# A change to a kernel

A Trainium2 kernel in raw Bass. Each change is traced through the code before it is run; then its result is given, and at the end why.

## The inputs

The reference program's inputs, by name, type and shape:

~~~text
x: float32 [8, 512, 256]
ctx_1024: float32 [8, 1024, 256]
mask_BxSxS2_bk0: bool [8, 512, 1024]
L0_xattn_w_q: float32 [256, 256]
L0_xattn_w_k: float32 [256, 256]
L0_xattn_w_v: float32 [256, 256]
L0_xattn_w_o: float32 [256, 256]
L0_ffn_w_router: float32 [256]
L0_ffn_W_qkv: float32 [768, 256]
L0_ffn_W_out: float32 [256, 256]
L0_ffn_g1: float32 [256]
L0_ffn_g2: float32 [256]
L0_ffn_W1: float32 [682, 256]
L0_ffn_W2: float32 [682, 256]
L0_ffn_W3: float32 [256, 682]
~~~

## The kernel

This version passes the check below. Parts that the changes do not touch are left out, as marked.

~~~python
from contextlib import ExitStack
import concourse.bass as bass
from concourse import mybir
P = 128
B = 8
S = 512
SK = 1024
D = 256
H = 16
HD = D // H
HV = HD + 1
KC = D // P
QT = S // P
KT = SK // P
WORDS = SK // 4
M2 = 2
H8 = H // M2
# ... lines 18 to 20 left out
N_PAIR = 3
CAP = 128
DFF = 682
FT = 6
# ... lines 25 to 28 left out
F32 = mybir.dt.float32
BF16 = mybir.dt.bfloat16
U8 = mybir.dt.uint8
I32 = mybir.dt.int32
ALU = mybir.AluOpType
ACT = mybir.ActivationFunctionType
# ... lines 35 to 41 stand in the diff
           ("P", "V0", 4, True), ("P", "K10", 5, False), ("F", "spread", 6, False), ("P", "K11:0", 7, False), ("P", "K11:1", 8, False),
           ("P", "xT0", 9, False), ("P", "xT1", 10, False), ("F", "gather", 11, False), ("P", "V1", 12, False),
           ("F", "hidT", 13, False), ("F", "kq", 14, False), ("F", "v", 15, False),
           ("F", "fs", FS_STEP, False), ("P", "Q0:0", 17, False), ("P", "Q0:1", 18, False), ("F", "pv", 19, False),
           ("P", "V2", 20, False), ("F", "wout", 21, False), ("P", "V3", 22, False), ("F", "hid2T", 23, False),
           ("F", "u0", 24, False), ("F", "w0", 25, False), ("F", "u1", 26, False), ("F", "w1", 27, False),
           ("F", "down:0", 28, False), ("F", "down:1", 29, False), ("P", "Q1:0", 30, False), ("P", "Q1:1", 31, False)]
ACT_SLOT = [("P", "K00", 0), ("P", "K01", 1), ("P", "K10", 5), ("F", "spread", 6), ("P", "K11", 8), ("P", "xT0", 9),
            ("P", "xT1", 10), ("F", "hidT", 13), ("F", "v", 15), ("F", "fs", FS_STEP), ("P", "differ", 21),
            ("F", "hid2T", 23), ("F", "u0", 24), ("F", "u1", 26)]
DVE_ORDER = [("A", "norm3"), ("F", "wo0"), ("F", "wo1"), ("P", "V0"), ("F", "y"), ("P", "stats"), ("P", "xn"), ("F", "rank0"),
             ("N", "norm0"), ("F", "rank1"), ("F", "rank2"), ("F", "rank3"), ("F", "gather"), ("P", "V1"), ("F", "base"),
             ("F", "kq"), ("N", "norm1"), ("P", "Q0"), ("F", "pv"), ("P", "V2"), ("F", "wout"), ("P", "V3"),
             ("N", "norm2"), ("F", "u0"), ("F", "w0"), ("F", "u1"), ("F", "w1"), ("F", "down"), ("P", "Q1")]
PE_SLOT_0 = [("I", "valid", 0, False), ("I", "V0", 0, False), ("I", "V1", 1, False), ("I", "K10", 2, False),
             ("I", "V2", 3, False), ("I", "K11", 4, False), ("I", "V3", 5, False), ("I", "Q1", 6, False), ("P", "K00", 8, False), ("P", "K01", 9, False),
             ("P", "K10", 10, False), ("P", "K11", 11, False), ("P", "V0", 12, False), ("P", "V1", 13, False),
             ("P", "xT0", 15, False), ("P", "xT1", 17, False), ("P", "V2", 18, False), ("P", "Q0", 19, False),
             ("P", "V3", 21, False), ("P", "Q1", 23, False)]
ACT_SLOT_0 = [("I", "K10", 2), ("I", "K11", 4), ("P", "K00", 8), ("P", "K01", 9), ("P", "K10", 10), ("P", "K11", 11),
              ("P", "xT0", 15), ("P", "xT1", 17), ("P", "differ", 20)]
# ... lines 63 to 75 stand in the diff
              "pv", "wout", "hid2T", "u0", "w0", "u1", "w1", "down"]
ACT_FFN_MAX = ["spread", "hidT", "v", "exp0", "exp1", "pT0", "pT1", "pT2", "pT3", "hid2T", "u0", "u1"]
DVE_FFN_MAX = ["wo0", "wo1", "y", "rank0", "rank1", "rank2", "rank3", "gather", "base", "kq", "sc0", "sc1", "soft0", "sc2", "sc3", "soft1",
               "pv", "wout", "u0", "w0", "u1", "w1", "down"]
POOL_FFN_MAX = ["var", "rms0", "rms1", "add"]
def program(nc, io, out):
    with ExitStack() as top:
        sb = lambda name, shape, dt=F32: top.enter_context(nc.sbuf_tensor(name, shape, dt))
        sem = lambda name: top.enter_context(nc.semaphore(name))
        pair_bank = [top.enter_context(nc.psum_tensor(f"pair_bank{i}", [P, 2, 512], F32)) for i in range(N_PAIR)]
        o_bank = top.enter_context(nc.psum_tensor("o_bank", [P, 512], F32))
        m_bank = top.enter_context(nc.psum_tensor("m_bank", [P, 512], F32))
        bank = [pair_bank[i // 2][:, i % 2] for i in range(2 * N_PAIR)] + [o_bank[:], m_bank[:]]
        ident = sb("ident", [P, P])
        ones_col = sb("ones_col", [P, 1])
        iota_r = sb("iota_r", [P, CAP])
        before = sb("before", [P, QT, S], BF16)
        block_of = sb("block_of", [P, H8])
        parity = sb("parity", [P, 2])
        causal = sb("causal", [P, CAP])
        neg_half = sb("neg_half", [P, QT])
        wq, wk, wv = (sb(n, [P, KC, D]) for n in ("wq_sb", "wk_sb", "wv_sb"))
        wo = sb("wo", [P, KC, D])
        wqkv = sb("wqkv", [P, KC, 3 * D])
        wout = sb("wout", [P, KC, D])
        w1, w2 = (sb(n, [P, KC, FT * P]) for n in ("w1", "w2"))
        w3 = sb("w3", [P, FT, D])
        wr_b, g1_b, g2_b = (sb(n, [P, D]) for n in ("wr_b", "g1_b", "g2_b"))
        valid = sb("valid", [P, B, KT])
        all_valid = sb("all_valid", [P, KT])
        ctx_in = sb("ctx_in", [P, KC, SK])
# ... lines 107 to 109 left out
        k_sb = [sb(f"k_sb{i}", [P, M2, SK]) for i in range(2)]
        q_sb = [sb(f"q_sb{i}", [P, M2, 2, S]) for i in range(2)]
# ... lines 112 to 120 left out
        o_t = sb("o_t", [P, KC, S])
        inv_all = sb("inv_all", [P, B * G, S // 32])
        x1 = sb("x1", [P, QT, D])
# ... lines 124 to 127 left out
        base = sb("base", [P, QT, D])
        stats2 = sb("stats2", [P, QT, 6])
        mv2 = sb("mv2", [P, QT, 2])
        veps2, rstd2 = sb("veps2", [P, QT]), sb("rstd2", [P, QT])
        score, rank = sb("score", [P, QT]), sb("rank", [P, QT, 2])
        all_scores = sb("all_scores", [P, S])
        ties = [sb(f"ties{i}", [P, S]) for i in range(2)]
# ... lines 135 to 140 left out
        hid_t = sb("hid_t", [P, KC, CAP])
        hid2_t = sb("hid2_t", [P, KC, CAP])
        k_f = sb("k_f", [P, M2, CAP])
        q_f = sb("q_f", [P, M2, 2, CAP])
# ... lines 145 to 166 left out
        bank_free = [sem(f"bank_free{i}") for i in range(8)]
        done = {n: sem(f"{n}_done") for n in (
            "K", "V", "xT", "Q", "wo", "spread", "gather", "hidT", "kq", "v", "sc", "pT", "pv", "wout", "hid2T", "u",
            "w", "down", "flag")}
        s_ready, s_free = [sem(f"s_ready{i}") for i in range(N_PAIR)], [sem(f"s_free{i}") for i in range(N_PAIR)]
        o_ready, o_free, o_t_ready = sem("o_ready"), sem("o_free"), sem("o_t_ready")
        xres_in, x1_free = sem("xres_in"), sem("x1_free")
        var2_ready, rstd2_ready = sem("var2_ready"), sem("rstd2_ready")
        score_ready, all_ready, sel_ready, added, add_done = (
            sem("score_ready"), sem("all_ready"), sem("sel_ready"), sem("added"), sem("add_done"))
        ms_ready, rms_ready, hid_ready, hidT_sb = sem("ms_ready"), sem("rms_ready"), sem("hid_ready"), sem("hidT_sb")
        v_s_ready, kq_sb, pf_ready, pf_causal = sem("v_s_ready"), sem("kq_sb"), sem("pf_ready"), sem("pf_causal")
# ... lines 179 to 181 left out
        base_ready, base_stored, checks_ready = sem("base_ready"), sem("base_stored"), sem("checks_ready")
# ... lines 183 to 191 left out
        def load_residual(sp, b):
            sp.wait_ge(x1_free, 1)
            sp.sem_inc(x1_free, -1)
            sp.dma_start(x1[:], io["x"][b].rearrange("(t p) d -> p t d", p=P)).then_inc(xres_in, 16)
# ... lines 196 to 199 left out
        def store(sp, b):
            sp.wait_ge(base_ready, 1)
            sp.sem_inc(base_ready, -1)
            sp.dma_start(out[b].rearrange("(t p) d -> p t d", p=P), base[:]).then_inc(base_stored, 16)
# ... lines 204 to 208 left out
        def product(dst, pairs, begins=True, ends=True):
            for n, (a, c) in enumerate(pairs):
                for j in strips:
                    last = nc.tensor.matmul(dst[j], a[:, j], c, start=(begins and n == 0),
                                            stop=(ends and n == len(pairs) - 1))
            return last
        def share(part, n):
            return range(n) if part is None else range(part * n // 2, (part + 1) * n // 2)
        def spare_products(n, dst):
            for k in range(n):
                last = nc.tensor.matmul(dst, before[:, 0, 0:P], before[:, 1], start=True, stop=True)
            return last
        def take_bank(pe, i):
            pe.wait_ge(bank_free[i], 1)
            pe.sem_inc(bank_free[i], -1)
            return bank[i]
        def pe_project(pe, stage, i, part=None):
            if stage[0] == "K":
# ... lines 227 to 230 left out
                dst = bank[i] if part == 1 else take_bank(pe, i)
                last = product(dst, [(wk[:, c, m * P:(m + 1) * P], ctx_in[:, c, half * 512:(half + 1) * 512])
                                     for c in share(part, KC)], part != 1, part != 0)
                if part != 0:
                    last.then_inc(done["K"], 1)
            elif stage[0] == "V":
                n = int(stage[1])
                dst = take_bank(pe, i)
                for e in range(2):
                    t = 2 * n + e
                    last = product(dst[:, e * D:(e + 1) * D],
                                   [(ctx_in[:, c, t * P:(t + 1) * P], wv[:, c, :]) for c in range(KC)])
                last.then_inc(done["V"], 1)
            elif stage[0:2] == "xT":
# ... lines 245 to 248 left out
                dst = take_bank(pe, i)
                transposes(dst, [xn[:, t, c * P:(c + 1) * P] for t in range(QT)]).then_inc(done["xT"], 1)
            elif stage[0] == "Q":
                m = int(stage[1])
                if m == 0 and part != 1:
                    pe.wait_ge(xT_sb, 2)
                    pe.sem_inc(xT_sb, -2)
                dst = bank[i] if part == 1 else take_bank(pe, i)
                last = product(dst, [(wq[:, c, m * P:(m + 1) * P], xn_t[:, c]) for c in share(part, KC)], part != 1, part != 0)
# ... lines 258 to 264 stand in the diff
                    pe.sem_inc(o_t_ready, -2)
                dst = take_bank(pe, i)
                for e in range(2):
                    t = 2 * pr + e
                    last = product(dst[:, e * D:(e + 1) * D], [(o_t[:, m, t * P:(t + 1) * P], wo[:, m]) for m in range(M2)])
                last.then_inc(done["wo"], 1)
            elif stage == "spread":
                pe.wait_ge(score_ready, 1)
                pe.sem_inc(score_ready, -1)
                dst = take_bank(pe, i)
                transposes(dst, [score[:, t:t + 1].broadcast_to([P, P]) for t in range(QT)]).then_inc(done["spread"], 1)
            elif stage == "gather":
                pe.wait_ge(sel_ready, 1)
                pe.sem_inc(sel_ready, -1)
                dst = take_bank(pe, i)
                product(dst[:, 0:D + 1], [(sel[:, t], y_tok[:, t]) for t in range(QT)]).then_inc(done["gather"], 1)
            elif stage == "hidT":
                pe.wait_ge(hid_ready, 1)
# ... lines 283 to 288 stand in the diff
                dst = take_bank(pe, i)
                for n, first in enumerate((D, D + P, 0, P)):
                    last = product(dst[:, n * CAP:(n + 1) * CAP],
                                   [(wqkv[:, c, first:first + P], hid_t[:, c]) for c in range(KC)])
                last.then_inc(done["kq"], 1)
            elif stage == "v":
                dst = take_bank(pe, i)
                product(dst[:, 0:D], [(hid_t[:, c], wqkv[:, c, 2 * D:3 * D]) for c in range(KC)]).then_inc(done["v"], 1)
            elif stage == "pv":
# ... lines 298 to 301 left out
                dst = take_bank(pe, i)
                for g in range(G):
                    m, par = g // 2, g % 2
                    for r in range(HG):
                        h = H8 * m + 2 * r + par
                        last = nc.tensor.matmul(dst[32 * r:32 * r + 32, g * CAP:(g + 1) * CAP], v_s[:, HV * h:HV * h + 32], p_head(h),
                                                start=True, stop=True)
                last.then_inc(done["pv"], 1)
            elif stage == "wout":
                pe.wait_ge(os_ready, 1)
                pe.sem_inc(os_ready, -1)
                dst = take_bank(pe, i)
                product(dst[:, 0:D], [(os_t[:, m], wout[:, m]) for m in range(M2)]).then_inc(done["wout"], 1)
            elif stage == "hid2T":
                pe.wait_ge(hid2_ready, 1)
                pe.sem_inc(hid2_ready, -1)
                dst = take_bank(pe, i)
                transposes(dst, [x_res[:, c * P:(c + 1) * P] for c in range(KC)]).then_inc(done["hid2T"], 1)
            elif stage in ("u0", "u1", "w0", "w1"):
                r = int(stage[1])
                if stage == "u0":
                    pe.wait_ge(hid2T_sb, 1)
                    pe.sem_inc(hid2T_sb, -1)
                w = w1 if stage[0] == "u" else w2
                dst = take_bank(pe, i)
                for f in range(3):
                    last = product(dst[:, f * P:(f + 1) * P],
                                   [(w[:, c, (3 * r + f) * P:(3 * r + f + 1) * P], hid2_t[:, c]) for c in range(KC)])
# ... lines 330 to 337 left out
            elif stage == "flag":
# ... lines 339 to 341 left out
                nc.tensor.matmul(bank[i][0:1, 0:3], ones_col[:], checks[:], start=True, stop=True).then_inc(done["flag"], 1)
# ... lines 343 to 345 left out
        def query_tile(b, s, r):
            m, par = s // KT // 2, s // KT % 2
            return q_sb[b % 2][32 * r:32 * r + 32, m, par, :]
        def ring(b, s, e, after=0):
            n = STEPS * b + s + max(b - 1, 0) + (b > 0 and s > FS_STEP) + after
            return (2 * n + e) % N_PAIR
        def pe_ffn_scores(pe, b, s):
            pe.wait_ge(kq_sb, 1)
            pe.sem_inc(kq_sb, -1)
# ... lines 355 to 404 left out
        def act_project(act, stage, b, i):
            if stage[0] == "K":
# ... lines 407 to 409 left out
                nc.scalar.activation(k_sb[b % 2][:, m, half * 512:(half + 1) * 512], bank[i], ACT.Copy
                                     ).then_inc(bank_free[i], 1)
                act.drain().then_inc(k_sb_ready, 1)
            elif stage[0:2] == "xT":
# ... lines 414 to 416 left out
                nc.scalar.activation(xn_t[:, c], bank[i], ACT.Copy).then_inc(bank_free[i], 1)
# ... lines 418 to 423 left out
        def act_ffn(act, stage, i):
            if stage == "spread":
                act.wait_ge(done["spread"], 1)
                act.sem_inc(done["spread"], -1)
                nc.scalar.activation(all_scores[:], bank[i], ACT.Copy).then_inc(bank_free[i], 1)
                act.drain().then_inc(all_ready, 1)
            elif stage == "hidT":
                act.wait_ge(done["hidT"], 1)
                act.sem_inc(done["hidT"], -1)
                nc.scalar.activation(hid_t[:], bank[i][:, 0:D].rearrange("p (c k) -> p c k", c=KC), ACT.Copy
                                     ).then_inc(bank_free[i], 1)
                act.drain().then_inc(hidT_sb, 1)
            elif stage == "v":
                act.wait_ge(done["v"], 1)
                act.sem_inc(done["v"], -1)
                nc.scalar.activation(by_head(v_s[:])[:, :, 0:HD], bank[i][:, 0:D].rearrange("p (h d) -> p h d", h=H), ACT.Copy
                                     ).then_inc(bank_free[i], 1)
                act.drain().then_inc(v_s_ready, 1)
            elif stage == "hid2T":
                act.wait_ge(done["hid2T"], 1)
                act.sem_inc(done["hid2T"], -1)
                nc.scalar.activation(hid2_t[:], bank[i][:, 0:D].rearrange("p (c k) -> p c k", c=KC), ACT.Copy
                                     ).then_inc(bank_free[i], 1)
                act.drain().then_inc(hid2T_sb, 1)
            elif stage in ("u0", "u1"):
# ... lines 449 to 453 left out
                nc.scalar.activation(half_tanh[r][:], bank[i][:, 0:3 * P], ACT.Tanh, scale=0.5).then_inc(tanh_ready, 1)
# ... lines 455 to 463 left out
        def dve_norm(dve, b, g):
            m, par = g // 2, g % 2
            dve.wait_ge(o_ready, 1)
            dve.sem_inc(o_ready, -1)
            nc.vector.transpose(o_blk[:], o_bank[:]).then_inc(o_free, 1)
# ... lines 469 to 474 left out
            if par == 1:
                dve.drain()
                nc.vector.transpose(o_t[:, m], o_nrm[:]).then_inc(o_t_ready, 1)
        def dve_project(dve, stage, b, i, ok, general=False):
            if stage == "stats":
# ... lines 480 to 484 left out
                for t in range(QT):
                    nc.vector.bn_aggr(mv[:, t], stats[:, t])
                dve.drain().then_inc(var_ready, 1)
            elif stage == "xn":
                dve.wait_ge(rstd_ready, 1)
                dve.sem_inc(rstd_ready, -1)
                if general:
                    nc.vector.tensor_tensor(rstd[:], rstd[:], has_key[:], ALU.mult)
                    dve.drain()
                for t in range(QT):
                    nc.vector.tensor_scalar(xn[:, t], x_in[:, t], mv[:, t, 0:1], rstd[:, t:t + 1],
                                            ALU.subtract, ALU.mult)
                dve.drain().then_inc(xn_ready, 1)
                dve.drain().then_inc(x_free, 1)
            elif stage[0] == "V":
# ... lines 500 to 505 left out
                for e in range(2):
                    t = 2 * n + e
                    last = nc.vector.tensor_scalar(by_head(va[b % 2][:, t])[:, :, 0:HD],
                                                   bank[i][:, e * D:(e + 1) * D].rearrange("p (h d) -> p h d", h=H),
                                                   ok[:, t:t + 1], None, ALU.mult)
                last.then_inc(bank_free[i], 1)
# ... lines 512 to 514 left out
            elif stage[0] == "Q":
# ... lines 516 to 518 left out
                for par in range(2):
                    last = nc.vector.tensor_scalar(q_sb[b % 2][:, m, par], bank[i], parity[:, par:par + 1], None, ALU.mult)
                last.then_inc(bank_free[i], 1)
                dve.drain().then_inc(q_sb_ready, 1)
        def square_sum(dve, src, col):
            nc.vector.scalar_tensor_tensor(out=squares[:], in0=src, scalar=1.0, in1=src, op0=ALU.mult, op1=ALU.mult,
                                           accum_out=ms[:, col:col + 1])
            dve.drain().then_inc(ms_ready, 1)
# ... lines 527 to 533 stand in the diff
                    dve.sem_inc(xres_in, -16)
                dve.wait_ge(done["wo"], 1)
                dve.sem_inc(done["wo"], -1)
                nc.vector.tensor_tensor(x1[:, 2 * pr:2 * pr + 2], x1[:, 2 * pr:2 * pr + 2],
                                        bank[i].rearrange("p (t d) -> p t d", t=2), ALU.add).then_inc(bank_free[i], 1)
                dve.drain()
                for t in (2 * pr, 2 * pr + 1):
                    nc.vector.bn_stats(stats2[:, t], x1[:, t])
                if pr == 1:
                    dve.drain()
                    for t in range(QT):
                        nc.vector.bn_aggr(mv2[:, t], stats2[:, t])
                    dve.drain().then_inc(var2_ready, 1)
            elif stage == "y":
                dve.wait_ge(rstd2_ready, 1)
                dve.sem_inc(rstd2_ready, -1)
                for t in range(QT):
                    nc.vector.tensor_scalar(y[:, t], x1[:, t], mv2[:, t, 0:1], rstd2[:, t:t + 1], ALU.subtract, ALU.mult)
                dve.drain()
                for t in range(QT):
                    unused = ties[t // 2][:, (t % 2) * D:(t % 2 + 1) * D]
                    nc.vector.scalar_tensor_tensor(out=unused, in0=y[:, t], scalar=1.0, in1=wr_b[:], op0=ALU.mult,
                                                   op1=ALU.mult, accum_out=score[:, t:t + 1])
# ... lines 557 to 570 stand in the diff
                    select(t - 1)
                if t == QT - 1:
# ... lines 573 to 578 stand in the diff
                nc.vector.tensor_copy(x_sel[:], bank[i][:, 0:D])
                dve.drain()
                square_sum(dve, x_sel[:], 0)
                dve.wait_ge(add_done, 1)
                dve.sem_inc(add_done, -1)
                nc.vector.tensor_scalar(row_of[:], bank[i][:, D:D + 1], float(S - 1), first_row[:], ALU.min, ALU.add
                                        ).then_inc(bank_free[i], 1)
                dve.drain()
                nc.vector.tensor_scalar(first_row[:], first_row[:], float(S), None, ALU.add)
                dve.wait_ge(rms_ready, 1)
                dve.sem_inc(rms_ready, -1)
                nc.vector.scalar_tensor_tensor(out=hid[:], in0=x_sel[:], scalar=ms[:, 0:1], in1=g1_b[:],
                                               op0=ALU.mult, op1=ALU.mult).then_inc(hid_ready, 1)
            elif stage == "base":
# ... lines 593 to 598 stand in the diff
                nc.vector.tensor_copy(k_f[:], bank[i][:, 0:D].rearrange("p (m k) -> p m k", m=M2))
                for par in range(2):
                    last = nc.vector.tensor_scalar(q_f[:, :, par], bank[i][:, D:2 * D].rearrange("p (m k) -> p m k", m=M2),
                                                   parity[:, par:par + 1], None, ALU.mult)
                last.then_inc(bank_free[i], 1)
                dve.drain().then_inc(kq_sb, 1)
            elif stage == "pv":
                dve.wait_ge(done["pv"], 1)
                dve.sem_inc(done["pv"], -1)
                nc.vector.transpose(o_blk[:], bank[i]).then_inc(bank_free[i], 1)
# ... lines 609 to 611 left out
                sums = o_blk[:].rearrange("p (m a c r) -> p m a c r", m=M2, a=2, r=32)
                inv = inv_f[:, b].rearrange("p (m a c) -> p m a c", m=M2, a=2)
                for par in range(2):
                    nc.vector.tensor_tensor(f_nrm[:, :, :, par * HD:(par + 1) * HD], sums[:, :, par, :, 0:HD],
                                            inv[:, :, par].unsqueeze(3).broadcast_to([P, M2, QT, HD]), ALU.mult)
# ... lines 617 to 619 left out
            elif stage == "wout":
                dve.wait_ge(done["wout"], 1)
                dve.sem_inc(done["wout"], -1)
                nc.vector.tensor_tensor(x_res[:], x_sel[:], bank[i][:, 0:D], ALU.add)
                dve.drain()
                square_sum(dve, x_res[:], 2)
                nc.vector.tensor_copy(att[:], bank[i][:, 0:D]).then_inc(bank_free[i], 1)
                dve.wait_ge(rms_ready, 1)
                dve.sem_inc(rms_ready, -1)
                nc.vector.scalar_tensor_tensor(out=x_res[:], in0=x_res[:], scalar=ms[:, 2:3], in1=g2_b[:],
                                               op0=ALU.mult, op1=ALU.mult).then_inc(hid2_ready, 1)
            elif stage in ("u0", "u1"):
# ... lines 632 to 634 left out
                nc.vector.scalar_tensor_tensor(out=silu2[r][:], in0=half_tanh[r][:], scalar=1.0, in1=bank[i][:, 0:3 * P],
                                               op0=ALU.add, op1=ALU.mult).then_inc(bank_free[i], 1)
                dve.drain().then_inc(tanh_free, 1)
            elif stage in ("w0", "w1"):
# ... lines 639 to 641 left out
                nc.vector.scalar_tensor_tensor(out=gate[:, 3 * r:3 * r + 3].rearrange("p f k -> p (f k)"), in0=bank[i][:, 0:3 * P],
                                               scalar=0.5, in1=silu2[r][:], op0=ALU.mult, op1=ALU.mult
                                               ).then_inc(bank_free[i], 1)
                dve.drain().then_inc(gate_ready, 1)
            elif stage == "check":
                nc.vector.tensor_scalar(ties[0][:, 0:B * S // 32], inv_f[:].rearrange("p b c -> p (b c)"), DEN_LOW, None,
                                        ALU.is_ge)
                dve.drain()
                nc.vector.scalar_tensor_tensor(out=ties[0][:, 0:B * S // 32], in0=inv_f[:].rearrange("p b c -> p (b c)"),
                                               scalar=DEN_HIGH, in1=ties[0][:, 0:B * S // 32], op0=ALU.is_le, op1=ALU.mult,
                                               accum_out=checks[:, 2:3])
                dve.drain().then_inc(checks_ready, 1)
            elif stage == "down":
                dve.wait_ge(done["down"], 1)
                dve.sem_inc(done["down"], -1)
                nc.vector.tensor_tensor(att[:], att[:], bank[i][:, 0:D], ALU.add).then_inc(bank_free[i], 1)
                dve.drain().then_inc(delta_ready, 1)
        def pool_project(pool, stage):
            if stage == "var":
                pool.wait_ge(var_ready, 1)
                pool.sem_inc(var_ready, -1)
                nc.gpsimd.tensor_scalar(veps[:], mv[:, :, 1], LN_EPS, None, ALU.add)
                pool.drain()
                nc.gpsimd.tensor_tensor(rstd[:], veps[:], neg_half[:], ALU.pow).then_inc(rstd_ready, 1)
            elif stage == "differ":
                pool.wait_ge(mask_ready, 32)
                pool.sem_inc(mask_ready, -32)
                first = mask_row[:].bitcast(I32)
                for t in range(QT):
                    last = nc.gpsimd.tensor_tensor(mask_words[:, t * WORDS:(t + 1) * WORDS], mask_words[:, t * WORDS:(t + 1) * WORDS],
                                                   first, ALU.subtract)
                last.then_inc(differ_ready, 1)
        def pool_ffn(pool, stage, n=None):
            if stage == "var":
                pool.wait_ge(var2_ready, 1)
                pool.sem_inc(var2_ready, -1)
                nc.gpsimd.tensor_scalar(veps2[:], mv2[:, :, 1], LN_EPS, None, ALU.add)
                pool.drain()
                nc.gpsimd.tensor_tensor(rstd2[:], veps2[:], neg_half[:], ALU.pow).then_inc(rstd2_ready, 1)
            elif stage == "causal":
                for e in range(2):
                    pool.wait_ge(pf_ready, 1)
                    pool.sem_inc(pf_ready, -1)
                    half = p_f[:, 2 * e:2 * e + 2].rearrange("p r m a k -> p (r m a) k")
                    last = nc.gpsimd.affine_select(out=half, in_=half, compare_op=ALU.is_ge, fill=0.0, base=0,
# ... lines 687 to 700 stand in the diff
                pool.sem_inc(ms_ready, -1)
                nc.gpsimd.tensor_scalar(ms[:, col + 1:col + 2], ms[:, col:col + 1], 1.0 / D, RMS_EPS, ALU.mult, ALU.add)
                pool.drain()
                nc.gpsimd.tensor_tensor(ms[:, col:col + 1], ms[:, col + 1:col + 2], neg_half[:, 0:1], ALU.pow
                                        ).then_inc(rms_ready, 1)
# ... lines 706 to 708 left out
        with ExitStack() as ctx:
# ... lines 710 to 716 left out
            def _(sp):
# ... lines 718 to 734 left out
                sp.dma_start(wo[:], io["woT"].rearrange("(c p) n -> p c n", p=P)).then_inc(w_in["ffn_w"], 16)
                sp.dma_start(wqkv[:], io["wqkvT"].rearrange("(c p) n -> p c n", p=P)).then_inc(w_in["ffn_w"], 16)
                sp.dma_start(wout[:], io["woutT"].rearrange("(c p) n -> p c n", p=P)).then_inc(w_in["ffn_w"], 16)
                sp.dma_start(w1[:, :, 0:DFF], io["w1T"].rearrange("(c p) n -> p c n", p=P)).then_inc(w_in["ffn_w"], 16)
# ... lines 739 to 743 left out
                for dst, name in ((wr_b, "w_router"), (g1_b, "g1"), (g2_b, "g2")):
                    sp.dma_start(dst[:], io[name].partition_broadcast(P)).then_inc(w_in["ffn_w"], 16)
                for b in range(B):
                    if b + 2 < B:
                        load_x(sp, b + 2)
                    if b > 0:
                        load_residual(sp, b)
                        store(sp, b - 1)
                    if b + 1 < B:
                        load_mask_and_row(b + 1)
# ... lines 754 to 760 stand in the diff
                nc.gpsimd.memset(before[:], 1.0).then_inc(before_set, 1)
                nc.gpsimd.memset(ident[:], 0.0)
                nc.gpsimd.memset(neg_half[:], -0.5)
                nc.gpsimd.memset(causal[:], 0.0)
                nc.gpsimd.memset(block_of[:], 1.0)
# ... lines 766 to 769 left out
                nc.gpsimd.affine_select(out=ident[:], in_=ident[:], compare_op=ALU.not_equal, fill=1.0, base=0,
                                        pattern=[[-1, P]], channel_multiplier=1)
                nc.gpsimd.affine_select(out=block_of[:], in_=block_of[:], compare_op=ALU.is_ge, fill=0.0,
                                        base=0, pattern=[[-HD, H8]], channel_multiplier=1)
                pool.drain()
                nc.gpsimd.affine_select(out=block_of[:], in_=block_of[:], compare_op=ALU.is_gt, fill=0.0,
                                        base=HD, pattern=[[HD, H8]], channel_multiplier=-1)
                pool.drain().then_inc(consts, 1)
                pool_project(pool, "var")
                nc.gpsimd.memset(w1[:, :, DFF:], 0.0)
# ... lines 780 to 784 left out
                nc.gpsimd.iota(y_tok[:, :, D], pattern=[[P, QT]], base=0, channel_multiplier=1,
                               allow_small_or_imprecise_dtypes=True)
                nc.gpsimd.iota(iota_r[:], pattern=[[1, CAP]], base=0, channel_multiplier=0,
                               allow_small_or_imprecise_dtypes=True)
                pool.wait_ge(spare_done, 1)
                for t in range(QT):
                    nc.gpsimd.affine_select(out=before[:, t], in_=before[:, t], compare_op=ALU.is_gt, fill=0.0,
                                            base=t * P, pattern=[[-1, S]], channel_multiplier=1)
                nc.gpsimd.affine_select(out=causal[:], in_=causal[:], compare_op=ALU.is_ge, fill=-1e30,
                                        base=0, pattern=[[-1, CAP]], channel_multiplier=1)
# ... lines 795 to 805 left out
            def _(act):
# ... lines 807 to 825 left out
                act_project(act, "differ", B - 1, MISC)
                for stage in ACT_FFN:
                    if stage == "fs":
                        act_ffn_scores(act, B - 1, STEPS - 1)
                    else:
                        act_ffn(act, stage, BANK_LAST[stage])
            @block.vector
            def _(dve):
                for s in bank_free:
# ... lines 835 to 840 left out
                dve.sem_inc(add_done, 1)
                nc.vector.memset(first_row[:], 0.0)
                dve_project(dve, "stats", 0, MISC, None)
                dve.wait_ge(consts, 1)
                nc.vector.tensor_reduce(parity[:], block_of[:].rearrange("p (h a) -> p a h", a=2), op=ALU.add, axis=AX.X)
                dve_project(dve, "xn", 0, MISC, None)
                dve_project(dve, "Q0", 0, BANK_FIRST["Q0"], None)
                dve.wait_ge(w_in["rows"], 16 * B)
                nc.vector.tensor_scalar(rows[:], rows_u8[:], -1.0, 1.0, ALU.mult, ALU.add).then_inc(valid_ready, 1)
                dve.wait_ge(valid_t, 1)
                nc.vector.tensor_copy(valid[:].rearrange("p b t -> p (b t)"), bank[BANK_FIRST["valid"]][:, 0:B * KT]
                                      ).then_inc(bank_free[BANK_FIRST["valid"]], 1)
                dve.drain()
                for b in range(B):
# ... lines 855 to 857 left out
                    for stage, kind in slots(b, DVE_ORDER if b > 0 else DVE_ORDER_0):
# ... lines 859 to 862 left out
                            dve_norm(dve, b, int(stage[4]))
                        elif kind in ("P", "I"):
                            dve_project(dve, stage, b + (kind == "P"), MISC, valid[:, b + (kind == "P")])
                        else:
                            dve_ffn(dve, stage, b - 1, MISC)
# ... lines 868 to 874 stand in the diff
                dve.drain()
                nc.vector.scalar_tensor_tensor(out=ties[0][:], in0=inv_all[:].rearrange("p n c -> p (n c)"), scalar=DEN_HIGH,
                                               in1=ties[0][:], op0=ALU.is_le, op1=ALU.mult, accum_out=checks[:, 0:1])
# ... lines 878 to 884 stand in the diff
                dve.sem_inc(done["flag"], -1)
                nc.vector.tensor_scalar(flags[0:1, 0:1], bank[BANK_LAST["flag"]][0:1, 0:1], float(P * B * G * S // 32), None,
                                        ALU.not_equal)
                nc.vector.tensor_scalar(flags[0:1, 1:2], bank[BANK_LAST["flag"]][0:1, 1:2], 0.0, None, ALU.is_gt)
                nc.vector.tensor_scalar(flags[0:1, 2:3], bank[BANK_LAST["flag"]][0:1, 2:3], float(P * B * S // 32), None,
# ... lines 890 to 894 left out
            def _(pe):
                def stage_part(name):
                    return name.split(":")[0], MISC, int(name.split(":")[1]) if ":" in name else None
                def valid_keys():
# ... lines 899 to 901 left out
                    dst = take_bank(pe, BANK_FIRST["valid"])
                    nc.tensor.transpose(dst[:, 0:B * KT], rows[:], ident[0:B * KT, 0:B * KT]).then_inc(valid_t, 1)
                pe.wait_ge(before_set, 1)
                spare_products(SPARE_FIRST, o_bank[:])
# ... lines 906 to 913 left out
                spare_products(SPARE_Q0, o_bank[:]).then_inc(spare_done, 1)
                for i in range(2 * N_PAIR):
                    pe.wait_ge(bank_free[i], 1)
                for b in range(B):
# ... lines 918 to 920 left out
                    for s in range(STEPS):
# ... lines 922 to 931 left out
                        for stage, at, early, kind in todo:
# ... lines 933 to 936 left out
                            elif at == s and not early and stage == "fs":
                                pe_ffn_scores(pe, b, s)
                            elif at == s and not early:
                                pe_ffn(pe, *stage_part(stage))
                pe_values(pe, B - 1, STEPS - 1)
                for p in range(N_PAIR):
                    pe.wait_ge(s_free[p], 1)
                for stage in PE_FFN:
# ... lines 945 to 951 stand in the diff
                        name, _, part = stage_part(stage)
                        pe_ffn(pe, name, BANK_LAST[name], part)
        with ExitStack() as ctx:
            own = lambda name, shape, dt=F32: ctx.enter_context(nc.sbuf_tensor(name, shape, dt))
            mask_bf = k_sb[1][:].rearrange("p m k -> p (m k)").bitcast(BF16).rearrange("p (t k) -> p t k", t=QT)
# ... lines 957 to 964 left out
            k_block = probs[1][:].rearrange("p r q -> p (r q)").rearrange("p (m h k) -> p m h k", m=M2, h=H8)
            sc = va[1][:].rearrange("p t n -> p (t n)")[:, 0:H * CAP].rearrange("p (h k) -> p h k", h=H)
# ... lines 967 to 974 left out
            def pe_ffn_max(pe, stage, i):
                n = int(stage[2])
                if stage == "sc0":
                    pe.wait_ge(kq_sb, 1)
                    pe.sem_inc(kq_sb, -1)
# ... lines 980 to 982 left out
                dst = take_bank(pe, i)
                if stage[0:2] == "sc":
                    m, e = n // 2, n % 2
                    nc.tensor.matmul(dst, q_f[:, m, 0], k_block[:, m, 4 * e:4 * e + 4, :], start=True, stop=True
# ... lines 987 to 989 left out
            def act_ffn_max(act, stage, i):
# ... lines 991 to 996 left out
                else:
# ... lines 998 to 1000 left out
                    nc.scalar.activation(p_f[:, 2 * (n % 2):2 * (n % 2) + 2, n // 2],
                                         bank[i].rearrange("p (r a k) -> p r a k", r=2, a=2), ACT.Copy
                                         ).then_inc(bank_free[i], 1)
# ... lines 1004 to 1006 left out
            def dve_ffn_max(dve, stage, i):
                if stage == "kq":
                    dve.wait_ge(done["kq"], 1)
                    dve.sem_inc(done["kq"], -1)
                    for m in range(M2):
                        nc.vector.tensor_tensor(
                            k_block[:, m], bank[i][:, m * CAP:(m + 1) * CAP].unsqueeze(1).broadcast_to([P, H8, CAP]),
                            block_of[:].unsqueeze(2).broadcast_to([P, H8, CAP]), ALU.mult)
                    nc.vector.tensor_copy(q_f[:, :, 0], bank[i][:, D:2 * D].rearrange("p (m k) -> p m k", m=M2)
                                          ).then_inc(bank_free[i], 1)
                    dve.drain().then_inc(kq_sb, 1)
                elif stage[0:2] == "sc":
# ... lines 1019 to 1021 left out
                    nc.vector.tensor_tensor(sc[:, 4 * n:4 * n + 4], bank[i].rearrange("p (h k) -> p h k", h=4),
                                            causal[:].unsqueeze(1).broadcast_to([P, 4, CAP]), ALU.add
                                            ).then_inc(bank_free[i], 1)
                else:
                    m = int(stage[4])
                    half = slice(H8 * m, H8 * m + H8)
                    nc.vector.tensor_reduce(s_max[:, half], sc[:, half], op=ALU.max, axis=AX.X)
                    dve.drain()
                    nc.vector.tensor_tensor(sc[:, half], sc[:, half],
                                            s_max[:, half].unsqueeze(2).broadcast_to([P, H8, CAP]),
                                            ALU.subtract).then_inc(scm_ready, 1)
# ... lines 1033 to 1038 stand in the diff
                        load_ctx(sp, b)
                        load_mask(sp, b)
                        load_residual(sp, b)
                        store(sp, b)
                    sp.wait_ge(added, 32 * B)
            @block.gpsimd
# ... lines 1045 to 1050 stand in the diff
                            pool_ffn(pool, stage, B + b)
            @block.scalar
            def _(act):
                general = act.value_load(flags_i[0:1, 0:1], min_val=0, max_val=1)
                with act.If(general == 1):
                    with act.Fori(0, B) as b:
                        for stage in ("K00", "K01", "K10", "K11", "xT0", "xT1"):
                            act_project(act, stage, 0, MISC)
# ... lines 1059 to 1064 left out
                        for stage in ACT_FFN_MAX:
                            if stage[0:2] in ("ex", "pT"):
                                act_ffn_max(act, stage, MISC)
                            else:
                                act_ffn(act, stage, MISC)
            @block.vector
            def _(dve):
                general = dve.value_load(flags_i[0:1, 0:1], min_val=0, max_val=1)
                with dve.If(general == 1):
                    nc.vector.tensor_scalar(lower[:], ident[:], -BIG, None, ALU.mult)
# ... lines 1075 to 1080 left out
                    with dve.Fori(0, B) as b:
                        dve_project(dve, "stats", 0, MISC, None)
# ... lines 1083 to 1086 left out
                        nc.vector.tensor_reduce(masked[:], mask_bf, op=ALU.add, axis=AX.X)
# ... lines 1088 to 1090 left out
                        for t in range(QT):
                            nc.vector.tensor_scalar(mask_fix[:, t], mask_bf[:, t], has_key[:, t:t + 1], None, ALU.mult)
# ... lines 1093 to 1106 left out
                        nc.vector.tensor_copy(neg_rows[0:H, :], bank[MISC][0:H, :]).then_inc(bank_free[MISC], 1)
# ... lines 1108 to 1219 left out
~~~

## The check

Each version is built for the chip and then run in the instruction-level simulator with its race detector on. The run must end, and the outputs must be finite and agree with the reference within bounds. A version can fail by a data race, a semaphore race, a deadlock, NaN or inf, wrong values, a read of memory that it has not written, or a refusal by the build. The simulator fills memory that was never written with NaN and refuses most reads of bytes that still belong to an earlier tile. The race detector takes semaphore waits and drains, with what follows from them, as order. Queue order serves between TensorE's matmuls and transposes, except in the row-tile case below; on another engine it does not order a compute instruction's write after an earlier compute instruction's read, whatever the distance. It also counts as data races, when nothing orders them, two engines on one PSUM bank and 32-partition quadrant, reads included; two matmuls from different row tiles of one tiling mode into one bank and quadrant; and two Pool instructions in which different Q7 cores both read or both write the same 16 partitions, the cores being counted from each operand's start partition. A wait on an engine's compute instruction covers its earlier compute instructions. Most reads of SBUF or PSUM bytes last written under another tensor's name are refused, padding included.

## Change 1, to the kernel above

~~~diff
--- before.py
+++ after.py
@@ -35,7 +35,7 @@
 AX = mybir.AxisListType
 MISC = 7
 BANK_FIRST = {"xT0": 0, "xT1": 1, "K00": 2, "Q0": 3, "K01": 4, "valid": MISC}
-BANK_LAST = {"wo0": 0, "wo1": 1, "spread": 7, "gather": 0, "hidT": 7, "kq": 0, "v": 1, "pv": 7, "wout": 0,
+BANK_LAST = {"wo": 0, "spread": 4, "rank0": 4, "rank1": 4, "rank2": 4, "rank3": 4, "gather": 0, "hidT": 7, "k,q": 0, "v": 2, "pv": 7, "wout": 0,
              "hid2T": 1, "flag": 6, "u0": 7, "w0": 0, "u1": 1, "w1": 2, "down": 3}
 FS_STEP = 16
 PE_SLOT = [("P", "K00", 0, False), ("P", "K01", 1, False), ("F", "wo0", 2, False), ("F", "wo1", 3, False),
@@ -63,13 +63,13 @@
 DVE_ORDER_0 = [("I", "V0"), ("I", "V1"), ("I", "V2"), ("I", "V3"), ("I", "Q1"), ("P", "stats"), ("N", "norm0"), ("P", "xn"), ("P", "V0"),
                ("P", "V1"), ("N", "norm1"), ("P", "V2"), ("P", "Q0"), ("P", "V3"), ("P", "Q1"), ("N", "norm2")]
 POOL_ORDER = [("F", "var"), ("P", "var"), ("F", "rms0"), ("F", "causal"), ("F", "rms1"), ("P", "differ"), ("F", "add")]
-PE_FFN = ["wo0", "wo1", "spread", "gather", "hidT", "kq", "v", "fs", "pv", "wout", "hid2T", "flag", "u0", "w0", "u1",
+PE_FFN = ["wo", "spread", "gather", "hidT", "k,q", "v", "fs", "pv", "wout", "hid2T", "flag", "u0", "u1", "w0",
           "w1", "down:0", "down:1"]
-ACT_FFN = ["spread", "hidT", "v", "fs", "hid2T", "u0", "u1"]
-DVE_FFN = ["wo0", "wo1", "y", "rank0", "rank1", "rank2", "rank3", "gather", "base", "kq", "pv", "wout", "check", "u0", "w0", "u1", "w1",
+ACT_FFN = ["hidT", "v", "fs", "hid2T", "u0", "u1"]
+DVE_FFN = ["wo", "score", "rank0", "rank1", "rank2", "rank3", "gather", "base", "k,q", "pv", "wout", "check", "u0", "u1", "w0", "w1",
            "down"]
 POOL_FFN = ["var", "rms0", "causal", "rms1", "add"]
-SPARE = {"wo0": 12, "spread": 24, "gather": 36, "hidT": 10, "pv": 14, "wout": 6, "hid2T": 10}
+SPARE = {"wo": 2, "spread": 17, "gather": 27, "hidT": 10, "pv": 14, "wout": 6, "hid2T": 10}
 SPARE_FIRST = 18
 SPARE_Q0 = 10
 PE_FFN_MAX = ["wo0", "wo1", "spread", "gather", "hidT", "kq", "v", "sc0", "sc1", "sc2", "sc3", "pT0", "pT1", "pT2", "pT3",
@@ -258,7 +258,16 @@
                 if part != 0:
                     last.then_inc(done["Q"], 1)
         def pe_ffn(pe, stage, i, part=None):
-            if stage in ("wo0", "wo1"):
+            if stage == "wo":
+                pe.wait_ge(o_t_ready, 1)
+                tiles = [take_bank(pe, i + t)[:, 0:D] for t in range(QT)]
+                for t in range(QT):
+                    product(tiles[t], [(o_t[:, 0, t * P:(t + 1) * P], wo[:, 0])], ends=False)
+                pe.wait_ge(o_t_ready, 2)
+                pe.sem_inc(o_t_ready, -2)
+                for t in range(QT):
+                    product(tiles[t], [(o_t[:, 1, t * P:(t + 1) * P], wo[:, 1])], begins=False).then_inc(done["wo"], 1)
+            elif stage in ("wo0", "wo1"):
                 pr = int(stage[2])
                 if pr == 0:
                     pe.wait_ge(o_t_ready, 2)
@@ -283,6 +292,16 @@
                 pe.sem_inc(hid_ready, -1)
                 dst = take_bank(pe, i)
                 transposes(dst, [hid[:, c * P:(c + 1) * P] for c in range(KC)]).then_inc(done["hidT"], 1)
+            elif stage == "k,q":
+                pe.wait_ge(hidT_sb, 1)
+                pe.sem_inc(hidT_sb, -1)
+                for e in range(2):
+                    dst = take_bank(pe, i + e)
+                    for n in range(2):
+                        first = (D if e == 0 else 0) + n * P
+                        last = product(dst[:, n * CAP:(n + 1) * CAP],
+                                       [(wqkv[:, c, first:first + P], hid_t[:, c]) for c in range(KC)])
+                    last.then_inc(done["kq"], 1)
             elif stage == "kq":
                 pe.wait_ge(hidT_sb, 1)
                 pe.sem_inc(hidT_sb, -1)
@@ -527,7 +546,33 @@
         def select(t):
             nc.vector.tensor_scalar(sel[:, t], iota_r[:], rank[:, t, 0:1], rank[:, t, 1:2], ALU.subtract, ALU.is_equal)
         def dve_ffn(dve, stage, b, i):
-            if stage in ("wo0", "wo1"):
+            if stage == "wo":
+                dve.wait_ge(xres_in, 16)
+                dve.sem_inc(xres_in, -16)
+                for t in range(QT):
+                    dve.wait_ge(done["wo"], 1)
+                    dve.sem_inc(done["wo"], -1)
+                    nc.vector.tensor_tensor(x1[:, t], x1[:, t], bank[i + t][:, 0:D], ALU.add).then_inc(bank_free[i + t], 1)
+                    dve.drain()
+                    nc.vector.bn_stats(stats2[:, t], x1[:, t])
+                dve.drain()
+                for t in range(QT):
+                    nc.vector.bn_aggr(mv2[:, t], stats2[:, t])
+                dve.drain().then_inc(var2_ready, 1)
+            elif stage == "score":
+                for t in range(QT):
+                    nc.vector.tensor_scalar(y[:, t], x1[:, t], mv2[:, t, 0:1], None, ALU.subtract)
+                dve.wait_ge(rstd2_ready, 1)
+                dve.sem_inc(rstd2_ready, -1)
+                dve.drain()
+                for t in range(QT):
+                    unused = ties[t // 2][:, (t % 2) * D:(t % 2 + 1) * D]
+                    nc.vector.scalar_tensor_tensor(out=unused, in0=y[:, t], scalar=rstd2[:, t:t + 1], in1=wr_b[:], op0=ALU.mult,
+                                                   op1=ALU.mult, accum_out=score[:, t:t + 1])
+                dve.drain().then_inc(score_ready, 1)
+                for t in range(QT):
+                    nc.vector.tensor_scalar(y[:, t], y[:, t], rstd2[:, t:t + 1], None, ALU.mult)
+            elif stage in ("wo0", "wo1"):
                 pr = int(stage[2])
                 if pr == 0:
                     dve.wait_ge(xres_in, 16)
@@ -557,14 +602,18 @@
                 dve.drain().then_inc(score_ready, 1)
             elif stage in ("rank0", "rank1", "rank2", "rank3"):
                 t = int(stage[4])
-                if t == 0:
+                others = all_scores[:] if i == MISC else bank[i]
+                if t == 0 and i == MISC:
                     dve.wait_ge(all_ready, 1)
                     dve.sem_inc(all_ready, -1)
+                elif t == 0:
+                    dve.wait_ge(done["spread"], 1)
+                    dve.sem_inc(done["spread"], -1)
                 ahead, behind = slice(0, (t + 1) * P), slice(t * P, S)
-                nc.vector.scalar_tensor_tensor(out=ties[0][:, ahead], in0=all_scores[:, ahead], scalar=score[:, t:t + 1],
+                nc.vector.scalar_tensor_tensor(out=ties[0][:, ahead], in0=others[:, ahead], scalar=score[:, t:t + 1],
                                                in1=before[:, t, ahead], op0=ALU.is_ge, op1=ALU.mult,
                                                accum_out=rank[:, t, 0:1])
-                nc.vector.scalar_tensor_tensor(out=ties[1][:, behind], in0=all_scores[:, behind], scalar=score[:, t:t + 1],
+                nc.vector.scalar_tensor_tensor(out=ties[1][:, behind], in0=others[:, behind], scalar=score[:, t:t + 1],
                                                in1=before[:, t, behind], op0=ALU.is_gt, op1=ALU.is_gt,
                                                accum_out=rank[:, t, 1:2])
                 if t > 0:
@@ -573,6 +622,8 @@
                     dve.drain()
                     select(t)
                     dve.drain().then_inc(sel_ready, 1)
+                    if i != MISC:
+                        dve.sem_inc(bank_free[i], 1)
             elif stage == "gather":
                 dve.wait_ge(done["gather"], 1)
                 dve.sem_inc(done["gather"], -1)
@@ -593,6 +644,17 @@
                 nc.vector.tensor_tensor(base[:], x1[:], y, ALU.add)
                 dve.drain().then_inc(x1_free, 1)
                 dve.drain().then_inc(base_ready, 1)
+            elif stage == "k,q":
+                dve.wait_ge(done["kq"], 1)
+                dve.sem_inc(done["kq"], -1)
+                nc.vector.tensor_copy(k_f[:], bank[i][:, 0:D].rearrange("p (m k) -> p m k", m=M2)).then_inc(bank_free[i], 1)
+                dve.wait_ge(done["kq"], 1)
+                dve.sem_inc(done["kq"], -1)
+                for par in range(2):
+                    last = nc.vector.tensor_scalar(q_f[:, :, par], bank[i + 1][:, 0:D].rearrange("p (m k) -> p m k", m=M2),
+                                                   parity[:, par:par + 1], None, ALU.mult)
+                last.then_inc(bank_free[i + 1], 1)
+                dve.drain().then_inc(kq_sb, 1)
             elif stage == "kq":
                 dve.wait_ge(done["kq"], 1)
                 dve.sem_inc(done["kq"], -1)
@@ -687,14 +749,15 @@
                                                    pattern=[[0, H8], [1, CAP]], channel_multiplier=-1)
                 last.then_inc(pf_causal, 1)
             elif stage == "add":
+                pool.wait_ge(base_stored, 16)
+                pool.sem_inc(base_stored, -16)
                 pool.wait_ge(delta_ready, 1)
                 pool.sem_inc(delta_ready, -1)
-                pool.wait_ge(base_stored, 16)
-                pool.sem_inc(base_stored, -16)
                 nc.gpsimd.indirect_dma_start(out.rearrange("b s d -> (b s) d"), bass.IndirectOffsetOnAxis(row_of[:, 0:1], 0),
                                              att[:], None, compute_op=ALU.add).then_inc(added, 16)
-                pool.wait_ge(added, 16 * (n + 1))
-                pool.sem_inc(add_done, 1)
+                if n != B - 1:
+                    pool.wait_ge(added, 16 * (n + 1))
+                    pool.sem_inc(add_done, 1)
             elif stage in ("rms0", "rms1"):
                 col = 2 * int(stage[3])
                 pool.wait_ge(ms_ready, 1)
@@ -754,7 +817,6 @@
                     if b + 2 < B:
                         load_ctx(sp, b + 2)
                 store(sp, B - 1)
-                sp.wait_ge(added, 16 * B)
             N_FFN_W = 10
             @block.gpsimd
             def _(pool):
@@ -868,7 +930,7 @@
                 dve.drain()
                 dve_norm(dve, B - 1, G - 1)
                 dve.drain()
-                for stage in ("wo0", "wo1", "y"):
+                for stage in DVE_FFN[:2]:
                     dve_ffn(dve, stage, B - 1, BANK_LAST.get(stage, MISC))
                     dve.drain()
                 nc.vector.tensor_scalar(ties[0][:], inv_all[:].rearrange("p n c -> p (n c)"), DEN_LOW, None, ALU.is_ge)
@@ -878,7 +940,7 @@
                 dve.wait_ge(mask_free, 1)
                 nc.vector.tensor_reduce(checks[:, 1:2], differs[:], op=ALU.add, axis=AX.X)
                 dve.drain()
-                for stage in DVE_FFN[3:]:
+                for stage in DVE_FFN[2:]:
                     dve_ffn(dve, stage, B - 1, BANK_LAST.get(stage, MISC))
                     dve.drain()
                 dve.wait_ge(done["flag"], 1)
@@ -945,7 +1007,7 @@
                     if stage == "spread":
                         pe.wait_ge(o_free, 1)
                     if stage in SPARE:
-                        spare_products(SPARE[stage], bank[1] if stage == "wo0" else o_bank[:])
+                        spare_products(SPARE[stage], bank[4] if stage == "wo" else o_bank[:])
                     if stage == "fs":
                         pe_ffn_scores(pe, B - 1, STEPS - 1)
                     else:
@@ -1033,6 +1095,7 @@
             @block.sync
             def _(sp):
                 general = sp.value_load(flags_i[0:1, 0:1], min_val=0, max_val=1)
+                sp.wait_ge(added, 16 * B)
                 with sp.If(general == 1):
                     with sp.Fori(0, B) as b:
                         load_x(sp, b)
@@ -1045,6 +1108,8 @@
             def _(pool):
                 general = pool.value_load(flags_i[0:1, 0:1], min_val=0, max_val=1)
                 with pool.If(general == 1):
+                    pool.wait_ge(added, 16 * B)
+                    pool.sem_inc(add_done, 1)
                     for b in range(B):
                         pool_project(pool, "var")
                         for stage in POOL_FFN_MAX:
~~~

### Trace

1. Hunks in order.
- Tables: `BANK_LAST` puts `wo` at 0 (banks 0 to 3), spread and ranks at 4, `k,q` at 0 (banks 0 and 1), and v moves from 1 to 2. The last-batch lists and `SPARE` follow.
- `pe_ffn` "wo": four banks, two passes, semaphores `o_t_ready` and `done["wo"]`. "k,q": two banks, two increments of `done["kq"]`.
- `dve_ffn` "wo" and "score": `x1`, `stats2`, `mv2`, `y`, `score`. Ranks read bank 4 and free it. "k,q" reads two banks.
- Pool "add": waits swapped; the last `added` wait and `add_done` are skipped.
- SP: final `added` wait moved to the second program, where Pool gives `add_done`.
- DVE slices become `[:2]` and `[2:]`; the spare target for "wo" is bank 4.

2. PE "wo". Does the split accumulation keep its sum? Pass one keeps `begins=True`, so start is True at n = 0, and has `ends=False`, so stop is False; pass two has `begins=False`, so start is False. `o_t[:, 0]` is written by norm1's transpose, which gives count 1; norm3 gives 2. The earlier batch's two counts are removed by its `wo0` before the DVE reaches norm1 of the last batch, because DVE `wo0` waits for PE. Values and order close.

3. Are banks 0 to 5 idle at that point? The loop `pe.wait_ge(s_free[p], 1)` over three pairs precedes it, and `bank_free[0..5]` still hold 1 from the wait without a decrement. Two spare products into bank 4 are also behind those waits. Spread later rewrites bank 4 on the same engine.

4. DVE "wo". For t = 0, 1, 2, 3 it waits one count and reads `bank[0 + t]`; PE writes no bank that is still being read. `x1[:, t]` is drained before `bn_stats`, and `stats2` before `bn_aggr`. `var2_ready` rides on a drain. Closed.

5. DVE "score". First `y = x1 - mean`, then the `rstd2_ready` wait and a drain, then `(y * rstd2) * wr_b` with accumulation. The old order of multiplications is the same in fp32; the dtype of `y` is not printed. The later in-place `y * rstd2` follows `dve.drain().then_inc(score_ready, 1)`, so the earlier reads of `y` are over. PE reads `y_tok` only after `sel_ready`, which follows further drains. The previous batch's gather was waited for through `done["gather"]`.

6. Spread and ranks. PE takes bank 4 and transposes; rank0 waits `done["spread"]`, and rank1 to rank3 follow on the same engine. ACT no longer has spread in `ACT_FFN`, so nobody else takes that count. `scalar_tensor_tensor` has one PSUM tensor (bank 4) and one SBUF tensor, which the DVE allows. `dve.sem_inc(bank_free[i], 1)` comes after rank3's drain, so all reads of bank 4 are done. PE moves on to gather only after `sel_ready`, also on that drain.

7. "k,q". PE writes K to bank 0 and Q to bank 1, each D = 256 columns. Bank 0 was freed by gather's `row_of`, bank 1 by "wo" at t = 1. DVE consumes `done["kq"]` one at a time; both increments come from PE in order. `k_f` and `q_f` are drained before `kq_sb`. Closed.

8. "v" is now in bank 2, which is `pair_bank[1][:, 0]`. ACT reads it:
`nc.scalar.activation(by_head(v_s[:])... bank[i][:, 0:D] ...).then_inc(bank_free[i], 1)`. The next PE stage is "fs", `pe_ffn_scores(pe, B - 1, STEPS - 1)`. Which pairs does it write? The causal stage consumes `pf_ready` for e = 0 and 1, and the scores for 16 heads of 128 by 128 take 2048 columns, which is four banks or two pairs.

9. The ring gives the pairs. Slots run to 31 and four groups times KT = 8 make STEPS = 32. For b = 7, s = 31: 224 + 31 + 6 + 1 = 262. The step's own scores use (524 + e) % 3, pairs 2 and 0. `(b > 0 and s > FS_STEP)` reserves one index after step 16 for fs, and `max(b - 1, 0)` one for each earlier batch, so fs is the index after its step, `after=1`: n = 263. Then (526 + e) % 3 gives 1 for e = 0 and 2 for e = 1. The fs scores go to pairs 1 and 2, banks 2 to 5. The call itself stands in lines left out; this reading comes from the formula.

10. Is PE's write to bank 2 held until ACT has read v? The printed wait is `pe.wait_ge(kq_sb, 1)`, which comes from DVE after K and Q and knows nothing of ACT. Ring pairs are guarded by `s_free`, and `s_free[1]` already holds its count from the main loop, before v was written. The count that marks the end of ACT's read is `bank_free[2]`, or `v_s_ready` after it. Any further wait in `pe_ffn_scores` is in lines left out, and none is printed.

11. The old table fits this reading: v in bank 1 and kq in bank 0 lay in pair 0, which fs at index 263 does not touch. K and Q in banks 0 and 1 would be safe under either reading, since `kq_sb` follows their reads. So v is the one tenant that entered an fs pair with its reader unordered. Bank 4 is safe: its ranks end before `sel_ready`, which gather, hidT and k,q all follow. "wo" banks 2 and 3 were read before `var2_ready`.

12. Consequence. PE issues v, then the fs matmuls into bank 2 as soon as `kq_sb` arrives, while ACT's copy of v may still be reading. The PSUM page states that a TensorE write with a ScalarE read on one bank and quadrant collides, and that separate engines need a semaphore. The detector counts this as a data race even when timing separates them.

13. Remaining places. u0, u1, w0, w1 use banks 7, 1, 0 and 2 with per-r buffers; their `tanh_free` waits are left out. Pool's "add" for n = 7 skips the wait, but SP waits `added` at 16 * B in the second program, and Pool waits there before `add_done`. Pool's next increment of `added` needs SP's store, so SP's wait is met only by the first eight. `DVE_FFN[:2]` and `[2:]` cover the list. `stage_part("k,q")` has no colon and finds its bank.

14. Weighing. Sums, counts and deadlock checks close. The fault met first is bank 2: ACT's v read against PE's fs write, with no printed wait from one to the other. It rests on fs using the next ring index and on no hidden wait for v. The forecast is a data race.

Verdict before the run: it fails with a data race (chance of passing: 21 in 100).

### Result

The version failed with a data race.

~~~text
PsumBankConflict: PSUM bank conflict (core 0): PE WRITE(pair_bank1) and the earlier Activation READ(pair_bank1) both use PSUM bank 2, partitions 0-31, and nothing orders them: the earlier instruction is Activation instruction #630 and engine PE is only synchronized with Activation instructions through #629.
Prior Instruction I-2578 : ACT Activation out=[dt.float32@v_s_set:[[288, 128], [17, 16], [1, 16]]] in=[dt.float32@pair_bank1_set:[[1024, 128], [1, 256]], 0, 1, 0] func=ActivationFunctionType.Copy  update:S[bank_free2]++1
Current Instruction I-12642 :  PE Matmult out=[dt.float32@pair_bank1_set:[[1024, 128], [1, 256]]] in=[dt.float32@q_f_set:[[512, 32], [1, 256]], dt.float32@k_f_set:[[256, 32], [1, 128]]] start_tensor_calc=True stop_tensor_calc=True tile_size=(32, 128) tile_position=(0, 0) 
~~~

## Trying a fix

Steps 8 to 12 found this fault: `ACT.Copy` #630 reads v from `pair_bank1`, bank 2, while PE's I-12642, an fs product of `q_f` and `k_f`, writes it; PE knows Activation only through #629. The entry `"v": 2` needs a bank outside fs pairs 1 and 2.

~~~diff
--- before.py
+++ after.py
@@ -36,5 +36,5 @@
 MISC = 7
 BANK_FIRST = {"xT0": 0, "xT1": 1, "K00": 2, "Q0": 3, "K01": 4, "valid": MISC}
-BANK_LAST = {"wo": 0, "spread": 4, "rank0": 4, "rank1": 4, "rank2": 4, "rank3": 4, "gather": 0, "hidT": 7, "k,q": 0, "v": 2, "pv": 7, "wout": 0,
+BANK_LAST = {"wo": 0, "spread": 4, "rank0": 4, "rank1": 4, "rank2": 4, "rank3": 4, "gather": 0, "hidT": 7, "k,q": 0, "v": 7, "pv": 7, "wout": 0,
              "hid2T": 1, "flag": 6, "u0": 7, "w0": 0, "u1": 1, "w1": 2, "down": 3}
 FS_STEP = 16
~~~

Bank 7 lies outside the ring. ACT frees it after hidT, before `hidT_sb`, so v can take it without waiting for Q's reader in bank 1. Then `pv` takes bank 7 only after ACT's copy of v has raised `bank_free[7]`. The counts stay one take to one release, and K, Q and the ranks keep their banks. A fault hidden after fs, in the reordered u and w stages or the moved `added` waits, remains the main risk, a smaller one than a clean run. Chance of passing: 86 in 100.

The patched version passed the check.

The run confirms that bank 7 removes the conflict on bank 2; the patched version was not run on a chip. The patch cures the fault: `take_bank` orders hidT, v and pv in one bank. It gives up v's own bank, so pv takes bank 7 after ACT's copy of v, which its operand `v_s` needs anyway. By the code, bank 1 would also serve, behind Q's reader (not run). That fs uses pair 2 rests on left-out lines.

## Why change 1 failed

The rule is the detector's: two engines' accesses to one PSUM bank and quadrant must be ordered, directly or through other waits. The Trainium skill's PSUM page backs it: a TensorE write overlapping a ScalarE read there raises `PSUM_COLLISION`, and the colliding read mostly gets wrong data.

Before the change v lay in bank 1, in pair 0, outside the fs ring pair.

On a chip the read can be harmed when the two overlap (not run).

The trace in hindsight. The forecast was right, and by the real cause. Steps 8 to 10 decided it: v in bank 2, fs at ring index 263 with its first scores on pair 1, and no printed wait on ACT's copy.

Step 10 is false where it says `kq_sb` "knows nothing of ACT". PE's k,q waits for `hidT_sb`, so `kq_sb` follows ACT's hidT copy; it is the later copy of v that it does not cover.

Steps 9 and 10 rested on left-out lines: the ring call for fs, taken as `after=1`, and the rest of `pe_ffn_scores`. The message settles both for pair 1. Neither it nor the passing run shows that fs also uses pair 2.

Step 9 is also inexact where it says "one for each earlier batch": `PE_SLOT_0` has no fs, so batch 0 adds none and the term is `b - 1`. Its sum of 262 is right.

To carry over. When a change moves a stage to another PSUM bank, list the accesses to that bank before and after it, reads included, and check that every two from different engines that share a 32-partition quadrant are ordered, directly or through other waits and drains. A ring guarded by `s_free` does not see a tenant that is released through `bank_free`.
